# A change to a kernel

A Trainium2 kernel in raw Bass. Each change is traced through the code before it is run; then its result is given, and at the end why.

## The kernel

This version passes the check below. Parts that the changes do not touch are left out, as marked.

~~~python
from contextlib import ExitStack
import numpy as np
import concourse.bass as bass
from concourse import mybir
ALU = mybir.AluOpType
ACT = mybir.ActivationFunctionType
AX = mybir.AxisListType
F32 = mybir.dt.float32
I32 = mybir.dt.int32
P = 128
VOCAB = [1000, 125000, 1000, 12500, 12500, 12500, 1000, 12500, 1000, 1250, 125000, 1250, 1250, 1000,
         1000, 1250, 1000, 1250, 125000, 1000, 1250, 1000, 12500, 1000, 1000, 1000]
NF = len(VOCAB)
D = 64
EW = 128
PR = 32
B = 512
CHUNKS = B // P
HALF = P // 2
TILES = HALF * NF // P
QUARTERS = 4
QB = HALF // QUARTERS
SLOTS = CHUNKS * QUARTERS
SPAN = 6
MAXD = 512
USED = 384
DENSE = 256
H1 = 512
H2 = 256
KZ = PR * PR // P
MOMENTS = PR + 2
KU = USED // P
KD = DENSE // P
EPS = 1e-5
def first_sample(t):
    return P * t // NF
def tiles_of(q):
    end = [-(-(q1 + 1) * QB * NF // P) for q1 in range(QUARTERS)]
    begin = end[q - 1] if q else 0
    return begin, end[q] - begin
def mix_parts(q):
    parts = []
    for t in range(TILES):
        lo = max(q * QB, first_sample(t))
        hi = min((q + 1) * QB, (P * (t + 1) - 1) // NF + 1)
        if lo < hi:
            parts.append((t, lo - first_sample(t), lo - q * QB, hi - lo))
    return parts
PACK = {}
# ... lines 50 to 53 left out
PACKED = max(end for _, end in PACK.values())
PAIR_PACK = {}
# ... lines 56 to 59 left out
PAIR_COLUMNS = max(end for _, end in PAIR_PACK.values())
def tower(nc, table, ids, offs, small, row_w, owner, dense_t, wd_t, pairs, wl, w1, w2, out):
    with ExitStack() as ctx:
        def sb(name, shape, dt=F32):
            return ctx.enter_context(nc.sbuf_tensor(name, shape, dt))
        def psum(name, shape):
            return ctx.enter_context(nc.psum_tensor(name, shape, F32))
        def sem(name):
            return ctx.enter_context(nc.semaphore(name))
        turn_ps = psum("turn_ps", [P, 512])
        quad_ps = psum("quad_ps", [P, 512])
        mix_ps = psum("mix_ps", [P, 512])
        dots_ps = psum("dots_ps", [P, 512])
        proj_ps = psum("proj_ps", [P, 2, 2, 512])
        o_ps = [turn_ps[:], quad_ps[:], mix_ps[:], proj_ps[:, 0, 0, :]]
        bl_ps = dots_ps
        xsum_ps = proj_ps[:, 0, 1, :]
        moment_ps = dots_ps[0:MOMENTS, :]
        dense_ps = [proj_ps[:, 1, 0, :], proj_ps[:, 1, 1, :], dots_ps[:], dots_ps[:]]
        ovar_ps = proj_ps[:, 1, 0, :]
        h1_ps = [dots_ps[:], proj_ps[:, 0, 1, :], proj_ps[:, 1, 1, :], o_ps[0]]
        h2_ps = o_ps[1:3]
        y_ps = o_ps[3][0:1, :]
        ids_sb = sb("ids_sb", [P, CHUNKS * TILES * 2], I32)
        offs_sb = sb("offs_sb", [P, CHUNKS * TILES * 2], I32)
        rows_sb = sb("rows_sb", [P, CHUNKS * TILES * 2], I32)
        e_rows = sb("e_rows", [P, TILES, 2 * D])
        e_unit = sb("e_unit", [P, TILES, 2 * D])
# ... lines 88 to 98 left out
        z_mine = sb("z_mine", [P, CHUNKS, PR + 1, PR])
        moments = sb("moments", [MOMENTS, CHUNKS, 4, PR])
        z_pairs = sb("z_pairs", [P, CHUNKS, 4, KZ, PR])
        small_sb = sb("small_sb", [P, PACKED])
        eye_sb, ws_sb, wsi_sb, gs_sb, gd_sb, bd_sb, gl_sb, bl_sb, b1_sb, b2_sb, w3_sb = (
            small_sb[:, begin:end] for begin, end in PACK.values())
# ... lines 105 to 114 left out
        ones = sb("ones", [P, P])
# ... lines 116 to 132 left out
        x_sq = sb("x_sq", [P, B])
        x_std = sb("x_std", [P, B])
        x_rstd = sb("x_rstd", [P, B])
        x_unit = sb("x_unit", [P, B])
        x_sb = sb("x_sb", [P, B])
        wl_sb = sb("wl_sb", [P, KZ, MAXD])
        wl_mean = sb("wl_mean", [P, KZ])
        w1_sb = sb("w1_sb", [P, KU + KD, H1])
        w1_g = sb("w1_g", [P, KU, H1])
        b1_all = sb("b1_all", [P, H1 // P])
# ... lines 143 to 146 left out
        h1_sum = o_sq
        o_sb = sb("o_sb", [P, KU, B])
        h1_dense = sb("h1_dense", [P, H1 // P, B])
        h1_sb = sb("h1_sb", [P, H1 // P, B])
        h2_sb = sb("h2_sb", [P, H2 // P, B])
        h1_unit = h1_sb
        y_out = sb("y_out", [1, B])
        ids_in, small_in, mixw_in, dense_in = sem("ids_in"), sem("small_in"), sem("mixw_in"), sem("dense_in")
        w1_in, wl_in, w2_in, out_done = sem("w1_in"), sem("wl_in"), sem("w2_in"), sem("out_done")
        pairs_in = sem("pairs_in")
        gathered = [sem(f"gathered{q}") for q in range(QUARTERS)]
        rows_ready = sem("rows_ready")
        consts = sem("consts")
        prep_dve, prep_pe, prep_act = sem("prep_dve"), sem("prep_pe"), sem("prep_act")
        turned, cols_ready, quad_done, var_ready, std_ready, unit_ready = (
            sem(n) for n in ("turned", "cols_ready", "quad_done", "var_ready", "std_ready", "unit_ready"))
        mixed, f_ready, projected, sq_ready, ssq_ready, stdp_ready = (
            sem(n) for n in ("mixed", "f_ready", "projected", "sq_ready", "ssq_ready", "stdp_ready"))
        y_ready, x_placed, dotted, z_saved, z_moved = (
            sem(n) for n in ("y_ready", "x_placed", "dotted", "z_saved", "z_moved"))
        chain = sem("chain")
        prod_done, rstdn_done, rstdp_done = (sem(n) for n in ("prod_done", "rstdn_done", "rstdp_done"))
        xsum_done, xsum_saved, pick_ready, moment_done, moment_saved, moment_ready = (
            sem(n) for n in ("xsum_done", "xsum_saved", "pick_ready", "moment_done", "moment_saved", "moment_ready"))
        o_done, osq_done, ovar_done, ostd_done, o_saved, z_by_act, z_by_dve, x_ready = (
            sem(n) for n in ("o_done", "osq_done", "ovar_done", "ostd_done", "o_saved", "z_by_act", "z_by_dve",
                             "x_ready"))
        bl_done, b1_ready, dense_done, dense_saved, wl_mean_ready, wl_ready, w1_ready, h1_summed = (
            sem(n) for n in ("bl_done", "b1_ready", "dense_done", "dense_saved", "wl_mean_ready", "wl_ready",
                             "w1_ready", "h1_summed"))
        h1_done, h1_ready, h2_done, h2_ready, top_done, y_done = (
            sem(n) for n in ("h1_done", "h1_ready", "h2_done", "h2_ready", "top_done", "y_done"))
        block = ctx.enter_context(nc.Block())
        def slots(eng, stages, extra=()):
            latest = max(late for late, _ in stages)
            extra = dict(extra)
            def slot(chunk, q, s=None):
                for late, stage in stages:
                    if s is None or 0 <= s - late < SLOTS:
                        stage(chunk + (q - late) // QUARTERS, (q - late) % QUARTERS)
                if s in extra:
                    extra[s]()
            peeled = -(-latest // QUARTERS) * QUARTERS
            for s in range(peeled):
                slot(s // QUARTERS, s % QUARTERS, s)
            with eng.Fori(peeled // QUARTERS, CHUNKS) as chunk:
                for q in range(QUARTERS):
                    slot(chunk, q)
            for s in range(SLOTS, SLOTS + latest):
                slot(s // QUARTERS, s % QUARTERS, s)
        def wait(eng, semaphore, count):
            if not isinstance(count, int) or count > 0:
                eng.wait_ge(semaphore, count)
        def move_last(copy, blocks):
            for k, c in blocks:
                last = copy(z_pairs[PR * c:PR * (c + 1), CHUNKS - 1, k, :, :],
                            z_mine[PR * k:PR * (k + 1), CHUNKS - 1, 1 + KZ * c:1 + KZ * (c + 1), :])
            return last
        def move_last_sums(copy):
            for k in range(4):
                last = copy(moments[0:PR, CHUNKS - 1, k, :], z_mine[PR * k:PR * (k + 1), CHUNKS - 1, 0, :])
            return last
        blocks = [(k, c) for k in range(4) for c in range(4)]
        @block.sync
        def _(sp):
            sp.dma_start(ids_sb[:], ids).then_inc(ids_in, 16)
            sp.dma_start(offs_sb[:], offs).then_inc(ids_in, 16)
            sp.dma_start(small_sb[:], small).then_inc(small_in, 16)
            sp.dma_start(wd_sb[:], wd_t).then_inc(dense_in, 16)
            sp.dma_start(dense_sb[:], dense_t).then_inc(dense_in, 16)
            sp.dma_start(row_w_sb[:], row_w).then_inc(mixw_in, 16)
            sp.dma_start(owner_sb[:], owner).then_inc(mixw_in, 16)
            sp.dma_start(w1_sb[:], w1).then_inc(w1_in, 16)
            sp.dma_start(pairs_sb[:], pairs).then_inc(pairs_in, 16)
            sp.dma_start(wl_sb[:], wl).then_inc(wl_in, 16)
            sp.dma_start(w2_sb[:], w2).then_inc(w2_in, 16)
            with sp.Fori(0, CHUNKS - 1) as chunk:
                sp.wait_ge(z_saved, chunk * QUARTERS + QUARTERS)
                for k in range(4):
                    for c in range(4):
                        sp.dma_start(
                            z_pairs[PR * c:PR * (c + 1), bass.ds(chunk, 1), k, :, :],
                            z_mine[PR * k:PR * (k + 1), bass.ds(chunk, 1), 1 + KZ * c:1 + KZ * (c + 1), :],
                        ).then_inc(z_moved, 16)
                    sp.dma_start(moments[0:PR, bass.ds(chunk, 1), k, :],
                                 z_mine[PR * k:PR * (k + 1), bass.ds(chunk, 1), 0, :]).then_inc(z_moved, 16)
            sp.wait_ge(y_done, 1)
            sp.dma_start(out, y_out[:]).then_inc(out_done, 16)
            sp.wait_ge(out_done, 16)
        @block.gpsimd
        def _(pool):
            pool.memset(ones[:], 1.0).then_inc(consts, 1)
            pool.memset(eps[:], EPS).then_inc(consts, 1)
            pool.memset(gram[:], 0.0).then_inc(consts, 1)
            pool.memset(feats[:, :, :, 0], 1.0).then_inc(consts, 1)
            pool.wait_ge(rows_ready, 1)
            for chunk in range(CHUNKS):
                for q in range(QUARTERS):
                    wait(pool, unit_ready, QUARTERS * (chunk - 1) + q + 1)
                    t0, nt = tiles_of(q)
                    for t in range(t0, t0 + nt):
                        for ab in range(2):
                            col = (chunk * TILES + t) * 2 + ab
                            pool.indirect_dma_start(
                                out=e_rows[:, t, D * ab:D * (ab + 1)], out_offset=None, in_=table,
                                in_offset=bass.IndirectOffsetOnAxis(ap=rows_sb[:, col:col + 1], axis=0),
                            ).then_inc(gathered[q], 16)
        @block.tensor
        def _(pe):
            pe.wait_ge(small_in, 16)
            pe.wait_ge(consts, 4)
            pe.wait_ge(prep_dve, 2)
            pe.matmul(quad_ps[:, 0:PR], ones[0:NF, :], wsi_c[:], start=True, stop=True).then_inc(prep_pe, 1)
            pe.transpose(turn_ps[:, 0:D], ws_c[:], eye_sb[0:D, 0:D]).then_inc(prep_pe, 1)
            pe.wait_ge(prep_act, 2)
            pe.matmul(mix_ps[:, 0:D], ws_rows[:].rearrange("p a d -> p (a d)"), ws_rows[:, 0, :], start=True,
                      stop=True).then_inc(prep_pe, 1)
            pe.wait_ge(prep_act, 3)
            pe.transpose(dots_ps[0:D, 0:EW], ws_grows[:], eye_sb).then_inc(prep_pe, 1)
            pe.wait_ge(dense_in, 32)
            pe.wait_ge(prep_dve, 3)
            for j in range(KD):
                mm = pe.matmul(proj_ps[:, 0, 0, :], wd_c[:, j, :], dense_sb[:, j, :], start=(j == 0), stop=(j == KD - 1))
            mm.then_inc(prep_pe, 1)
            pe.wait_ge(prep_act, 6)
            pe.matmul(proj_ps[:, 0, 1, :], ones[:], x_sq[:], start=True, stop=True).then_inc(prep_pe, 1)
            def top_dense(j):
                for c in range(KD):
                    mm = pe.matmul(dense_ps[j], w1_sb[:, KU + c, P * j:P * (j + 1)], dense_sb[:, c, :],
                                   start=(c == 0), stop=(c == KD - 1))
                mm.then_inc(dense_done, 1)
            def top_early():
                pe.wait_ge(w1_in, 16)
                for j in range(H1 // P):
                    for c in range(KU):
                        mm = pe.matmul(bl_ps[:, j:j + 1], w1_sb[:, c, P * j:P * (j + 1)], bl_sb[:, c:c + 1],
                                       start=(c == 0), stop=(c == KU - 1))
                mm.then_inc(bl_done, 1)
                top_dense(0)
                top_dense(1)
                pe.wait_ge(x_ready, 1)
                pe.matmul(xsum_ps, ones[:], x_sb[:], start=True, stop=True).then_inc(xsum_done, 1)
            def top_middle():
                pe.wait_ge(b1_ready, 1)
                pe.wait_ge(xsum_saved, 1)
                top_dense(2)
                pe.wait_ge(dense_saved, 2)
            def top_late():
                pe.wait_ge(dense_saved, 3)
                top_dense(3)
                pe.wait_ge(dense_saved, 4)
                pe.wait_ge(wl_in, 16)
                pe.wait_ge(pick_ready, 1)
                for c in range(KZ):
                    mm = pe.matmul(moment_ps, pick[:, c, :], wl_sb[:, c, :], start=(c == 0), stop=(c == KZ - 1))
                mm.then_inc(moment_done, 1)
                pe.wait_ge(moment_saved, 1)
            def turn(chunk, q):
                t0, nt = tiles_of(q)
                s = chunk * QUARTERS + q
                pe.wait_ge(gathered[q], chunk * (32 * nt) + 32 * nt)
                wait(pe, cols_ready, s)
                for t in range(nt):
                    mm = pe.transpose(turn_ps[:, P * t:P * (t + 1)], e_rows[:, t0 + t, :], eye_sb)
                mm.then_inc(turned, 1)
            def mix(chunk, q):
                s = chunk * QUARTERS + q
                pe.wait_ge(unit_ready, s + 1)
                wait(pe, f_ready, 2 * s)
                for n, (t, lo, at, number) in enumerate(mix_parts(q)):
                    mm = pe.matmul(mix_ps[:, PR * at:PR * (at + number)], e_unit[:, t, :],
                                   mixw_sb[:, t, lo:lo + number, :].rearrange("k b p -> k (b p)"),
                                   start=(n == 0), stop=(n == len(mix_parts(q)) - 1), skip_group_check=True)
                mm.then_inc(mixed, 1)
            def quad(chunk, q):
                _, nt = tiles_of(q)
                s = chunk * QUARTERS + q
                pe.wait_ge(cols_ready, s + 1)
                wait(pe, var_ready, s)
                for t in range(nt):
                    mm = pe.matmul(quad_ps[:, P * t:P * (t + 1)], e_cols[:, q % 2, P * t:P * (t + 1)], gram[:],
                                   start=True, stop=True)
                mm.then_inc(quad_done, 1)
            def dots(chunk, q):
                s = chunk * QUARTERS + q
                pe.wait_ge(y_ready, s + 1)
                pe.wait_ge(x_placed, s + 1)
                wait(pe, z_saved, s)
                for g in range(2 * QB // 4):
                    for k in range(4):
                        f = feats[:, q % 2, 4 * g + k, :]
                        mm = pe.matmul(dots_ps[PR * k:PR * (k + 1), (PR + 1) * g:(PR + 1) * (g + 1)], f[:, 2:PR + 2],
                                       f[:, 0:PR + 1], start=True, stop=True)
                mm.then_inc(dotted, 1)
            def project(chunk, q):
                s = chunk * QUARTERS + q
                wait(pe, y_ready, s - 1)
                for ab in range(2):
                    pe.wait_ge(f_ready, 2 * s + ab + 1)
                    pe.matmul(proj_ps[:, q % 2, ab, :], proj_w[:], f_sb[:, q % 2, ab, :], start=True,
                              stop=True).then_inc(projected, 1)
            def chunks_o(j, first, number):
                for c in range(KZ):
                    pe.matmul(o_ps[j][:, P * first:P * (first + number)], wl_sb[:, c, P * j:P * (j + 1)],
                                   z_pairs[:, first:first + number, :, c, :].rearrange("p s k g -> p (s k) g"),
                                   start=(c == 0), stop=False)
                return pe.matmul(o_ps[j][:, P * first:P * (first + number)], moment_w[:, P * j:P * (j + 1)],
                                 moments[:, first:first + number, :, :].rearrange("p s k g -> p (s k g)"),
                                 start=False, stop=True)
            def early_o(j):
                if j == 0:
                    pe.wait_ge(wl_ready, 1)
                    pe.wait_ge(moment_ready, 1)
                    pe.wait_ge(z_moved, 16 * 20 * (CHUNKS - 1))
                    pe.wait_ge(cols_ready, SLOTS)
                if j == 1:
                    pe.wait_ge(var_ready, SLOTS)
                if j == 2:
                    pe.wait_ge(f_ready, 2 * SLOTS)
                chunks_o(j, 0, CHUNKS - 1)
            slots(pe, [(1, quad), (2, mix), (0, turn), (4, dots), (2, project)],
                  extra=[(1, top_early), (2, top_middle), (3, top_late)] + [(SLOTS + 1, lambda: early_o(0)), (SLOTS + 2, lambda: early_o(1)),
                                                                      (SLOTS + 3, lambda: early_o(2))])
            pe.wait_ge(y_ready, SLOTS)
            chunks_o(3, 0, CHUNKS - 1)
            pe.wait_ge(z_by_act, 1)
            pe.wait_ge(z_by_dve, 1)
            for j in range(MAXD // P):
                chunks_o(j, CHUNKS - 1, 1).then_inc(o_done, 1)
            def add_squares(j):
                pe.wait_ge(osq_done, j + 1)
                return pe.matmul(ovar_ps, ones[:], o_sq[:, j, :], start=(j == 0), stop=(j == MAXD // P - 1))
            for j in range(MAXD // P - 1):
                add_squares(j)
            pe.wait_ge(z_saved, SLOTS)
            pe.wait_ge(w1_ready, 1)
            pe.wait_ge(w2_in, 16)
# ... lines 384 to 391 left out
            for c in range(H1 // P):
                pe.wait_ge(h1_ready, c + 1)
                for j in range(H2 // P):
                    mm = pe.matmul(h2_ps[j], w2_sb[:, c, P * j:P * (j + 1)], h1_sb[:, c, :], start=(c == 0),
# ... lines 396 to 403 left out
        def _(act):
            act.wait_ge(consts, 4)
            act.activation(x_std[:, 0:1], eps[:, 0:1], ACT.Sqrt)
            act.wait_ge(small_in, 16)
            act.wait_ge(prep_pe, 1)
            for half in range(2):
                for ab in range(2):
                    last = act.copy(f_sb[D:D + 1, half, ab, :].rearrange("p (b q) -> p b q", q=PR),
                                    quad_ps[D:D + 1, 0:PR].unsqueeze(1).to_broadcast([1, QB, PR]))
            last.then_inc(prep_act, 1)
            act.wait_ge(prep_pe, 2)
            act.copy(ws_rows[:], turn_ps[:, 0:D].unsqueeze(1).to_broadcast([P, 2, D])).then_inc(prep_act, 1)
            act.activation(ws_grows[:], turn_ps[:, 0:D], ACT.Copy, scale=gs_sb[:, 0:1]).then_inc(prep_act, 1)
            act.wait_ge(prep_pe, 3)
            act.copy(gram[0:D, 0:D], mix_ps[0:D, 0:D])
            act.copy(gram[D:P, D:P], mix_ps[D:P, 0:D]).then_inc(prep_act, 1)
            act.wait_ge(prep_pe, 4)
            act.copy(proj_w[D:D + 1, :], ws_sb[D:D + 1, :])
            act.copy(proj_w[0:D, :], dots_ps[0:D, 0:EW]).then_inc(prep_act, 1)
            act.wait_ge(prep_pe, 5)
            act.activation(x_sq[:], proj_ps[:, 0, 0, :], ACT.Square).then_inc(prep_act, 1)
            act.wait_ge(prep_pe, 6)
            act.activation(x_std[:], proj_ps[:, 0, 1, :], ACT.Sqrt, bias=eps[:, 0:1], scale=1.0 / EW).then_inc(prep_act, 1)
            def square(chunk, q):
                s = chunk * QUARTERS + q
                act.wait_ge(projected, 2 * s + 2)
                wait(act, ssq_ready, s)
                act.activation(y_sq[:].rearrange("p b q -> p (b q)"),
                               proj_ps[:, q % 2, :, :].rearrange("p a n -> p (a n)"), ACT.Square).then_inc(sq_ready, 1)
            def save_cols(chunk, q):
                _, nt = tiles_of(q)
                s = chunk * QUARTERS + q
                act.wait_ge(turned, s + 1)
                wait(act, quad_done, s - 1)
                act.copy(e_cols[:, q % 2, 0:P * nt], turn_ps[:, 0:P * nt]).then_inc(cols_ready, 1)
            def save_f(chunk, q):
                s = chunk * QUARTERS + q
                act.wait_ge(mixed, s + 1)
                wait(act, projected, 2 * s - 2)
                for ab in range(2):
                    act.copy(f_sb[0:D, q % 2, ab, :], mix_ps[D * ab:D * (ab + 1), :]).then_inc(f_ready, 1)
            def root_n(chunk, q):
                s = chunk * QUARTERS + q
                act.wait_ge(var_ready, s + 1)
                act.activation(std_n[:], var_n[:], ACT.Sqrt, bias=eps[:, 0:1], scale=1.0 / EW).then_inc(std_ready, 1)
            def root_p(chunk, q):
                s = chunk * QUARTERS + q
                act.wait_ge(ssq_ready, s + 1)
                act.activation(std_p[:], var_p[:], ACT.Sqrt, bias=eps[:, 0:1], scale=1.0 / PR).then_inc(stdp_ready, 1)
            def place_x(chunk, q):
                s = chunk * QUARTERS + q
                act.wait_ge(x_ready, 1)
                wait(act, dotted, s - 1)
                x = x_sb[:].rearrange("p (s k q a i) -> p s k q a i", s=CHUNKS, k=4, q=QUARTERS, a=2)
                for ab in range(2):
                    src = x[:, bass.ds(chunk, 1), :, q, ab, :].rearrange("p s k i -> p (s i) k")
                    last = act.copy(feats[:, q % 2, QB * ab:QB * (ab + 1), 1].rearrange("p (i k) -> p i k", k=4), src)
                last.then_inc(x_placed, 1)
            def save_z(chunk, q):
                s = chunk * QUARTERS + q
                act.wait_ge(dotted, s + 1)
                n = 2 * QB // 4
                act.copy(z_mine[:, bass.ds(chunk, 1), :, n * q:n * (q + 1)].rearrange("p s c g -> p (s c) g"),
                         dots_ps[:, 0:(PR + 1) * n].rearrange("p (g c) -> p c g", c=PR + 1)).then_inc(z_saved, 1)
            def save_dense(first, number):
                act.wait_ge(b1_ready, 1)
                for j in range(first, first + number):
                    act.wait_ge(dense_done, j + 1)
                    act.activation(h1_dense[:, j, :], dense_ps[j], ACT.Identity,
                                   bias=b1_all[:, j:j + 1]).then_inc(dense_saved, 1)
            def save_xsum():
                act.wait_ge(xsum_done, 1)
                act.copy(moments[PR:PR + 1, :, :, :].rearrange("p s k g -> p (s k g)"),
                         xsum_ps[PR:PR + 1, :]).then_inc(xsum_saved, 1)
            def save_moment_w():
                act.wait_ge(moment_done, 1)
                act.activation(moment_w[:], moment_ps, ACT.Copy, scale=gsi_m[0:MOMENTS, :]).then_inc(moment_saved, 1)
            def gain_wl():
                act.wait_ge(wl_mean_ready, 1)
                for c in range(KZ):
                    last = act.activation(wl_sb[:, c, :], wl_sb[:, c, :], ACT.Identity, bias=wl_bias[:, c:c + 1],
                                          scale=wl_gain[:, c:c + 1])
                last.then_inc(wl_ready, 1)
            def gain_w1():
                for c in range(KU):
                    last = act.activation(w1_g[:, c, :], w1_sb[:, c, :], ACT.Copy, scale=gl_sb[:, c:c + 1])
                last.then_inc(w1_ready, 1)
            slots(act, [(3, square), (3, root_p), (2, save_f), (1, root_n), (0, save_cols), (3, place_x), (4, save_z)],
                  extra=[(1, save_xsum), (2, lambda: save_dense(0, 2)),
                         (3, lambda: (save_dense(2, 2), save_moment_w())), (SLOTS, gain_wl),
                         (SLOTS + 1, gain_w1)])
            act.wait_ge(z_saved, SLOTS)
            move_last(act.copy, blocks[10:]).then_inc(z_by_act, 1)
            for j in range(MAXD // P):
                act.wait_ge(*((o_saved, j + 1) if j < KU else (o_done, j + 1)))
                act.activation(o_sq[:, j, :], o_sb[:, j, :] if j < KU else o_ps[j], ACT.Square).then_inc(osq_done, 1)
            act.wait_ge(ovar_done, 1)
            act.activation(o_std[:], ovar_ps, ACT.Sqrt, bias=eps[:, 0:1], scale=1.0 / MAXD).then_inc(ostd_done, 1)
            for j in range(H1 // P):
                act.wait_ge(h1_summed, j + 1)
                act.activation(h1_sb[:, j, :], h1_sum[:, j, :], ACT.Relu).then_inc(h1_ready, 1)
            for j in range(H2 // P):
                act.wait_ge(h2_done, j + 1)
                act.activation(h2_sb[:, j, :], h2_ps[j], ACT.Relu, bias=b2_sb[:, j:j + 1]).then_inc(h2_ready, 1)
            act.wait_ge(top_done, 1)
            act.copy(y_out[:], y_ps).then_inc(y_done, 1)
        @block.vector
        def _(dve):
            links = [0]
            def link(instruction):
                links[0] += 1
                instruction.then_inc(chain, 1)
                dve.wait_ge(chain, links[0])
            def centre(out, in_, mean, width):
                link(dve.tensor_reduce(mean, in_, AX.X, ALU.add))
                link(dve.tensor_scalar(mean, mean, 1.0 / width, None, ALU.mult))
                return dve.tensor_tensor(out, in_, mean.unsqueeze(2).to_broadcast(list(in_.shape)), ALU.subtract)
            dve.wait_ge(ids_in, 32)
            dve.tensor_tensor(rows_sb[:], ids_sb[:], offs_sb[:], ALU.add).then_inc(rows_ready, 1)
            dve.wait_ge(small_in, 16)
            centre(ws_c[:].unsqueeze(1), ws_sb[0:D, :].unsqueeze(1), ws_mean[:], EW).then_inc(prep_dve, 1)
# ... lines 525 to 527 left out
            dve.memset(var_n[:], 1.0)
            dve.memset(moments[PR:MOMENTS, :, :, :], 1.0)
            dve.wait_ge(mixw_in, 32)
            link(centre(row_w_sb[:], row_w_sb[:], row_w_mean[:], PR))
            wide = [P, TILES, SPAN, PR]
            dve.tensor_tensor(mixw_sb[:], row_w_sb[:].unsqueeze(2).to_broadcast(wide),
                              owner_sb[:].unsqueeze(3).to_broadcast(wide), ALU.mult).then_inc(prep_dve, 1)
            def variance_p(chunk, q):
                s = chunk * QUARTERS + q
                dve.wait_ge(sq_ready, s + 1)
                wait(dve, stdp_ready, s)
                dve.tensor_reduce(var_p[:], y_sq[:], AX.X, ALU.add).then_inc(ssq_ready, 1)
            def variance_n(chunk, q):
                t0, nt = tiles_of(q)
                s = chunk * QUARTERS + q
                dve.wait_ge(quad_done, s + 1)
                wait(dve, std_ready, s)
                dve.wait_ge(gathered[q], chunk * (32 * nt) + 32 * nt)
                dve.tensor_tensor(e_prod[:, 0:2 * nt, :].rearrange("p a d -> p (a d)"), quad_ps[:, 0:P * nt],
                                  e_rows[:, t0:t0 + nt, :].rearrange("p t d -> p (t d)"), ALU.mult).then_inc(prod_done, 1)
                dve.wait_ge(prod_done, s + 1)
                dve.tensor_reduce(var_n[:, 0:2 * nt], e_prod[:, 0:2 * nt, :], AX.X, ALU.add).then_inc(var_ready, 1)
            def norm_p(chunk, q):
                s = chunk * QUARTERS + q
                wide = [P, 2 * QB, PR]
                dve.wait_ge(stdp_ready, s + 1)
                dve.reciprocal(rstd_p[:], std_p[:]).then_inc(rstdp_done, 1)
                dve.wait_ge(rstdp_done, s + 1)
                wait(dve, dotted, s - 1)
                dve.tensor_tensor(feats[:, q % 2, :, 2:PR + 2],
                                  proj_ps[:, q % 2, :, :].rearrange("p a (b q) -> p (a b) q", q=PR),
                                  rstd_p[:].unsqueeze(2).to_broadcast(wide), ALU.mult).then_inc(y_ready, 1)
            def norm_n(chunk, q):
                t0, nt = tiles_of(q)
                s = chunk * QUARTERS + q
                dve.wait_ge(std_ready, s + 1)
                dve.reciprocal(rstd_n[:], std_n[:]).then_inc(rstdn_done, 1)
                dve.wait_ge(rstdn_done, s + 1)
                wait(dve, mixed, s - QUARTERS + 1 + (q < QUARTERS - 1))
                dve.tensor_tensor(e_unit[:, t0:t0 + nt, :].rearrange("p t (a d) -> p (t a) d", d=D),
                                  e_rows[:, t0:t0 + nt, :].rearrange("p t (a d) -> p (t a) d", d=D),
                                  rstd_n[:, 0:2 * nt].unsqueeze(2).to_broadcast([P, 2 * nt, D]),
                                  ALU.mult).then_inc(unit_ready, 1)
            def finish_x():
                dve.wait_ge(prep_act, 7)
                link(dve.reciprocal(x_rstd[:], x_std[:]))
                link(dve.tensor_tensor(x_unit[:], proj_ps[:, 0, 0, :], x_rstd[:], ALU.mult))
                dve.tensor_scalar(x_sb[:], x_unit[:], gd_sb[:, 0:1], bd_sb[:, 0:1], ALU.mult, ALU.add).then_inc(x_ready, 1)
                dve.wait_ge(bl_done, 1)
                dve.tensor_tensor(b1_all[:], bl_ps[:, 0:H1 // P], b1_sb, ALU.add).then_inc(b1_ready, 1)
            def mean_wl():
                dve.wait_ge(wl_in, 16)
                link(dve.tensor_reduce(wl_mean[:], wl_sb[:], AX.X, ALU.add))
                link(dve.tensor_scalar(wl_mean[:], wl_mean[:], -1.0 / MAXD, None, ALU.mult))
                dve.tensor_tensor(wl_bias[:], wl_mean[:], wl_gain[:], ALU.mult).then_inc(wl_mean_ready, 1)
            def choose_moments():
                dve.wait_ge(pairs_in, 16)
                shape = [P, KZ, MOMENTS]
                link(dve.tensor_tensor(pick_p[:], is_p.unsqueeze(1).to_broadcast(shape),
                                       bsi_c.unsqueeze(2).to_broadcast(shape), ALU.mult))
                link(dve.tensor_tensor(pick_c[:], is_c.rearrange("p (k m) -> p k m", m=MOMENTS),
                                       bsi_p.unsqueeze(2).to_broadcast(shape), ALU.mult))
                link(dve.tensor_tensor(pick[:], pick_p[:], pick_c[:], ALU.add))
                link(dve.tensor_tensor(one_w[:], bsi_p, bsi_c, ALU.mult))
                dve.tensor_scalar(pick[:, :, MOMENTS - 1], one_w[:], float(EW), None, ALU.mult).then_inc(pick_ready, 1)
                link(dve.tensor_tensor(wl_gain[:], gsi_p, gsi_c, ALU.mult))
            def centre_moment_w():
                dve.wait_ge(moment_saved, 1)
                link(dve.tensor_reduce(moment_mean[:], moment_w[:], AX.X, ALU.add))
                link(dve.tensor_scalar(moment_mean[:], moment_mean[:], 1.0 / MAXD, None, ALU.mult))
                dve.tensor_scalar(moment_w[:], moment_w[:], moment_mean[:, 0:1], None,
                                  ALU.subtract).then_inc(moment_ready, 1)
            slots(dve, [(3, variance_p), (1, variance_n), (3, norm_p), (1, norm_n)],
                  extra=[(1, finish_x), (2, choose_moments), (3, mean_wl), (SLOTS, centre_moment_w)])
            dve.wait_ge(z_saved, SLOTS)
            move_last_sums(dve.tensor_copy)
            move_last(dve.tensor_copy, blocks[:10]).then_inc(z_by_dve, 1)
            for c in range(KU):
                dve.wait_ge(o_done, c + 1)
                dve.tensor_copy(o_sb[:, c, :], o_ps[c]).then_inc(o_saved, 1)
            dve.wait_ge(ostd_done, 1)
            link(dve.reciprocal(o_rstd[:], o_std[:]))
            for j in range(H1 // P):
                dve.wait_ge(h1_done, j + 1)
                link(dve.tensor_tensor(h1_unit[:, j, :], h1_ps[j], o_rstd[:], ALU.mult))
                dve.tensor_tensor(h1_sum[:, j, :], h1_unit[:, j, :], h1_dense[:, j, :], ALU.add).then_inc(h1_summed, 1)
def kernel(**inputs):
    import concourse.bacc as bacc
    from concourse.bass_utils import run_bass_kernel_spmd
    a = {k: np.asarray(v) for k, v in inputs.items()}
    def by_partition(m):
        return np.ascontiguousarray(m.reshape(-1, P, m.shape[1]).transpose(1, 0, 2))
    def columns(v):
        return np.ascontiguousarray(v.reshape(-1, P).T)
    order = np.arange(B).reshape(CHUNKS, 2, QUARTERS, QB // 4, 4).transpose(0, 4, 2, 1, 3).reshape(-1)
    small = np.zeros((P, PACKED), np.float32)
    def put(name, v):
        begin, end = PACK[name]
        small[:v.shape[0], begin:end] = v
# ... lines 627 to 643 left out
    first = np.array([first_sample(t) for t in range(TILES)])[:, None]
    owner = ((sample - first)[:, :, None] == np.arange(SPAN)).astype(np.float32).transpose(1, 0, 2)
    wl = np.zeros((4, PR, KZ, MAXD), np.float32)
# ... lines 647 to 661 left out
    w1 = a["W_top1"]
# ... lines 663 to 677 left out
    args = [nc.dram_tensor(f"{name}_dram", v.shape, mybir.dt.from_np(v.dtype), kind="ExternalInput").ap()
            for name, v in arrays.items()]
    args.append(nc.dram_tensor("out_dram", (1, B), F32, kind="ExternalOutput").ap())
# ... lines 681 to 686 left out
~~~

## The check

Each version is built for the chip and then run in the instruction-level simulator with its race detector on. The run must end, and the outputs must be finite and agree with the reference within bounds. A version can fail by a data race, a semaphore race, a deadlock, NaN or inf, wrong values, a read of memory that it has not written, or a refusal by the build. The simulator fills memory that was never written with NaN and refuses most reads of bytes that still belong to an earlier tile.

## Change 1, to the kernel above

~~~diff
--- before.py
+++ after.py
@@ -29,6 +29,7 @@
 H2 = 256
 KZ = PR * PR // P
 MOMENTS = PR + 2
+EARLY = 2
 KU = USED // P
 KD = DENSE // P
 EPS = 1e-5
@@ -75,7 +76,7 @@
         bl_ps = dots_ps
         xsum_ps = proj_ps[:, 0, 1, :]
         moment_ps = dots_ps[0:MOMENTS, :]
-        dense_ps = [proj_ps[:, 1, 0, :], proj_ps[:, 1, 1, :], dots_ps[:], dots_ps[:]]
+        dense_ps = [proj_ps[:, 1, 0, :], proj_ps[:, 1, 1, :], dots_ps[:], mix_ps[:]]
         ovar_ps = proj_ps[:, 1, 0, :]
         h1_ps = [dots_ps[:], proj_ps[:, 0, 1, :], proj_ps[:, 1, 1, :], o_ps[0]]
         h2_ps = o_ps[1:3]
@@ -153,7 +154,7 @@
         y_out = sb("y_out", [1, B])
         ids_in, small_in, mixw_in, dense_in = sem("ids_in"), sem("small_in"), sem("mixw_in"), sem("dense_in")
         w1_in, wl_in, w2_in, out_done = sem("w1_in"), sem("wl_in"), sem("w2_in"), sem("out_done")
-        pairs_in = sem("pairs_in")
+        pairs_in, w1_dense_in = sem("pairs_in"), sem("w1_dense_in")
         gathered = [sem(f"gathered{q}") for q in range(QUARTERS)]
         rows_ready = sem("rows_ready")
         consts = sem("consts")
@@ -162,8 +163,8 @@
             sem(n) for n in ("turned", "cols_ready", "quad_done", "var_ready", "std_ready", "unit_ready"))
         mixed, f_ready, projected, sq_ready, ssq_ready, stdp_ready = (
             sem(n) for n in ("mixed", "f_ready", "projected", "sq_ready", "ssq_ready", "stdp_ready"))
-        y_ready, x_placed, dotted, z_saved, z_moved = (
-            sem(n) for n in ("y_ready", "x_placed", "dotted", "z_saved", "z_moved"))
+        y_ready, x_placed, dotted, z_saved, z_moved, z_moved_late = (
+            sem(n) for n in ("y_ready", "x_placed", "dotted", "z_saved", "z_moved", "z_moved_late"))
         chain = sem("chain")
         prod_done, rstdn_done, rstdp_done = (sem(n) for n in ("prod_done", "rstdn_done", "rstdp_done"))
         xsum_done, xsum_saved, pick_ready, moment_done, moment_saved, moment_ready = (
@@ -179,13 +180,13 @@
         block = ctx.enter_context(nc.Block())
         def slots(eng, stages, extra=()):
             latest = max(late for late, _ in stages)
-            extra = dict(extra)
             def slot(chunk, q, s=None):
                 for late, stage in stages:
                     if s is None or 0 <= s - late < SLOTS:
                         stage(chunk + (q - late) // QUARTERS, (q - late) % QUARTERS)
-                if s in extra:
-                    extra[s]()
+                for after, work in extra:
+                    if s == after:
+                        work()
             peeled = -(-latest // QUARTERS) * QUARTERS
             for s in range(peeled):
                 slot(s // QUARTERS, s % QUARTERS, s)
@@ -214,22 +215,29 @@
             sp.dma_start(small_sb[:], small).then_inc(small_in, 16)
             sp.dma_start(wd_sb[:], wd_t).then_inc(dense_in, 16)
             sp.dma_start(dense_sb[:], dense_t).then_inc(dense_in, 16)
+            sp.dma_start(w1_sb[:, KU:KU + KD, :], w1[:, KU:KU + KD, :]).then_inc(w1_dense_in, 16)
             sp.dma_start(row_w_sb[:], row_w).then_inc(mixw_in, 16)
             sp.dma_start(owner_sb[:], owner).then_inc(mixw_in, 16)
-            sp.dma_start(w1_sb[:], w1).then_inc(w1_in, 16)
             sp.dma_start(pairs_sb[:], pairs).then_inc(pairs_in, 16)
-            sp.dma_start(wl_sb[:], wl).then_inc(wl_in, 16)
+            sp.wait_ge(gathered[0], 32 * tiles_of(0)[1])
+            sp.dma_start(w1_sb[:, 0:KU, :], w1[:, 0:KU, :]).then_inc(w1_in, 16)
+            for q in range(1, QUARTERS):
+                sp.wait_ge(gathered[q], 32 * tiles_of(q)[1])
+                begin, end = (q - 1) * KZ // 3, q * KZ // 3
+                sp.dma_start(wl_sb[:, begin:end, :], wl[:, begin:end, :]).then_inc(wl_in, 16)
             sp.dma_start(w2_sb[:], w2).then_inc(w2_in, 16)
-            with sp.Fori(0, CHUNKS - 1) as chunk:
+            def move_z(chunk, semaphore):
                 sp.wait_ge(z_saved, chunk * QUARTERS + QUARTERS)
                 for k in range(4):
+                    mine = z_mine[PR * k:PR * (k + 1), bass.ds(chunk, 1), :, :]
                     for c in range(4):
-                        sp.dma_start(
-                            z_pairs[PR * c:PR * (c + 1), bass.ds(chunk, 1), k, :, :],
-                            z_mine[PR * k:PR * (k + 1), bass.ds(chunk, 1), 1 + KZ * c:1 + KZ * (c + 1), :],
-                        ).then_inc(z_moved, 16)
-                    sp.dma_start(moments[0:PR, bass.ds(chunk, 1), k, :],
-                                 z_mine[PR * k:PR * (k + 1), bass.ds(chunk, 1), 0, :]).then_inc(z_moved, 16)
+                        sp.dma_start(z_pairs[PR * c:PR * (c + 1), bass.ds(chunk, 1), k, :, :],
+                                     mine[:, :, 1 + KZ * c:1 + KZ * (c + 1), :]).then_inc(semaphore, 16)
+                    sp.dma_start(moments[0:PR, bass.ds(chunk, 1), k, :], mine[:, :, 0, :]).then_inc(semaphore, 16)
+            with sp.Fori(0, EARLY) as chunk:
+                move_z(chunk, z_moved)
+            for chunk in range(EARLY, CHUNKS - 1):
+                move_z(chunk, z_moved_late)
             sp.wait_ge(y_done, 1)
             sp.dma_start(out, y_out[:]).then_inc(out_done, 16)
             sp.wait_ge(out_done, 16)
@@ -268,34 +276,32 @@
             for j in range(KD):
                 mm = pe.matmul(proj_ps[:, 0, 0, :], wd_c[:, j, :], dense_sb[:, j, :], start=(j == 0), stop=(j == KD - 1))
             mm.then_inc(prep_pe, 1)
-            pe.wait_ge(prep_act, 6)
-            pe.matmul(proj_ps[:, 0, 1, :], ones[:], x_sq[:], start=True, stop=True).then_inc(prep_pe, 1)
             def top_dense(j):
                 for c in range(KD):
                     mm = pe.matmul(dense_ps[j], w1_sb[:, KU + c, P * j:P * (j + 1)], dense_sb[:, c, :],
                                    start=(c == 0), stop=(c == KD - 1))
                 mm.then_inc(dense_done, 1)
-            def top_early():
+            pe.wait_ge(w1_dense_in, 16)
+            top_dense(0)
+            pe.wait_ge(prep_act, 6)
+            pe.matmul(proj_ps[:, 0, 1, :], ones[:], x_sq[:], start=True, stop=True).then_inc(prep_pe, 1)
+            for j in range(1, H1 // P):
+                top_dense(j)
+            def sum_x():
+                pe.wait_ge(x_ready, 1)
+                pe.matmul(xsum_ps, ones[:], x_sb[:], start=True, stop=True).then_inc(xsum_done, 1)
+                pe.wait_ge(dense_saved, H1 // P)
+            def top_bl():
                 pe.wait_ge(w1_in, 16)
                 for j in range(H1 // P):
                     for c in range(KU):
                         mm = pe.matmul(bl_ps[:, j:j + 1], w1_sb[:, c, P * j:P * (j + 1)], bl_sb[:, c:c + 1],
                                        start=(c == 0), stop=(c == KU - 1))
                 mm.then_inc(bl_done, 1)
-                top_dense(0)
-                top_dense(1)
-                pe.wait_ge(x_ready, 1)
-                pe.matmul(xsum_ps, ones[:], x_sb[:], start=True, stop=True).then_inc(xsum_done, 1)
-            def top_middle():
+                pe.wait_ge(xsum_saved, 1)
+            def weigh_moments():
                 pe.wait_ge(b1_ready, 1)
-                pe.wait_ge(xsum_saved, 1)
-                top_dense(2)
-                pe.wait_ge(dense_saved, 2)
-            def top_late():
-                pe.wait_ge(dense_saved, 3)
-                top_dense(3)
-                pe.wait_ge(dense_saved, 4)
-                pe.wait_ge(wl_in, 16)
+                pe.wait_ge(wl_in, 16 * 3)
                 pe.wait_ge(pick_ready, 1)
                 for c in range(KZ):
                     mm = pe.matmul(moment_ps, pick[:, c, :], wl_sb[:, c, :], start=(c == 0), stop=(c == KZ - 1))
@@ -357,22 +363,27 @@
                 if j == 0:
                     pe.wait_ge(wl_ready, 1)
                     pe.wait_ge(moment_ready, 1)
-                    pe.wait_ge(z_moved, 16 * 20 * (CHUNKS - 1))
+                    pe.wait_ge(z_moved, 16 * 20 * EARLY)
                     pe.wait_ge(cols_ready, SLOTS)
                 if j == 1:
                     pe.wait_ge(var_ready, SLOTS)
                 if j == 2:
                     pe.wait_ge(f_ready, 2 * SLOTS)
-                chunks_o(j, 0, CHUNKS - 1)
+                if j == 3:
+                    pe.wait_ge(y_ready, SLOTS)
+                chunks_o(j, 0, EARLY)
             slots(pe, [(1, quad), (2, mix), (0, turn), (4, dots), (2, project)],
-                  extra=[(1, top_early), (2, top_middle), (3, top_late)] + [(SLOTS + 1, lambda: early_o(0)), (SLOTS + 2, lambda: early_o(1)),
-                                                                      (SLOTS + 3, lambda: early_o(2))])
-            pe.wait_ge(y_ready, SLOTS)
-            chunks_o(3, 0, CHUNKS - 1)
+                  extra=[(1, sum_x), (1, top_bl), (3, weigh_moments), (SLOTS, lambda: early_o(0)),
+                         (SLOTS + 1, lambda: early_o(1)), (SLOTS + 2, lambda: early_o(2)),
+                         (SLOTS + 3, lambda: early_o(3))])
+            pe.wait_ge(z_moved_late, 16 * 20 * (CHUNKS - 1 - EARLY))
+            for j in range(2):
+                chunks_o(j, EARLY, CHUNKS - 1 - EARLY)
             pe.wait_ge(z_by_act, 1)
             pe.wait_ge(z_by_dve, 1)
             for j in range(MAXD // P):
-                chunks_o(j, CHUNKS - 1, 1).then_inc(o_done, 1)
+                first = CHUNKS - 1 if j < 2 else EARLY
+                chunks_o(j, first, CHUNKS - first).then_inc(o_done, 1)
             def add_squares(j):
                 pe.wait_ge(osq_done, j + 1)
                 return pe.matmul(ovar_ps, ones[:], o_sq[:, j, :], start=(j == 0), stop=(j == MAXD // P - 1))
@@ -424,6 +435,9 @@
             act.activation(x_sq[:], proj_ps[:, 0, 0, :], ACT.Square).then_inc(prep_act, 1)
             act.wait_ge(prep_pe, 6)
             act.activation(x_std[:], proj_ps[:, 0, 1, :], ACT.Sqrt, bias=eps[:, 0:1], scale=1.0 / EW).then_inc(prep_act, 1)
+            for j in range(H1 // P):
+                act.wait_ge(dense_done, j + 1)
+                act.copy(h1_dense[:, j, :], dense_ps[j]).then_inc(dense_saved, 1)
             def square(chunk, q):
                 s = chunk * QUARTERS + q
                 act.wait_ge(projected, 2 * s + 2)
@@ -465,12 +479,6 @@
                 n = 2 * QB // 4
                 act.copy(z_mine[:, bass.ds(chunk, 1), :, n * q:n * (q + 1)].rearrange("p s c g -> p (s c) g"),
                          dots_ps[:, 0:(PR + 1) * n].rearrange("p (g c) -> p c g", c=PR + 1)).then_inc(z_saved, 1)
-            def save_dense(first, number):
-                act.wait_ge(b1_ready, 1)
-                for j in range(first, first + number):
-                    act.wait_ge(dense_done, j + 1)
-                    act.activation(h1_dense[:, j, :], dense_ps[j], ACT.Identity,
-                                   bias=b1_all[:, j:j + 1]).then_inc(dense_saved, 1)
             def save_xsum():
                 act.wait_ge(xsum_done, 1)
                 act.copy(moments[PR:PR + 1, :, :, :].rearrange("p s k g -> p (s k g)"),
@@ -485,13 +493,12 @@
                                           scale=wl_gain[:, c:c + 1])
                 last.then_inc(wl_ready, 1)
             def gain_w1():
+                act.wait_ge(w1_in, 16)
                 for c in range(KU):
                     last = act.activation(w1_g[:, c, :], w1_sb[:, c, :], ACT.Copy, scale=gl_sb[:, c:c + 1])
                 last.then_inc(w1_ready, 1)
             slots(act, [(3, square), (3, root_p), (2, save_f), (1, root_n), (0, save_cols), (3, place_x), (4, save_z)],
-                  extra=[(1, save_xsum), (2, lambda: save_dense(0, 2)),
-                         (3, lambda: (save_dense(2, 2), save_moment_w())), (SLOTS, gain_wl),
-                         (SLOTS + 1, gain_w1)])
+                  extra=[(1, save_xsum), (2, gain_w1), (3, save_moment_w), (3, gain_wl)])
             act.wait_ge(z_saved, SLOTS)
             move_last(act.copy, blocks[10:]).then_inc(z_by_act, 1)
             for j in range(MAXD // P):
@@ -501,7 +508,8 @@
             act.activation(o_std[:], ovar_ps, ACT.Sqrt, bias=eps[:, 0:1], scale=1.0 / MAXD).then_inc(ostd_done, 1)
             for j in range(H1 // P):
                 act.wait_ge(h1_summed, j + 1)
-                act.activation(h1_sb[:, j, :], h1_sum[:, j, :], ACT.Relu).then_inc(h1_ready, 1)
+                act.activation(h1_sb[:, j, :], h1_sum[:, j, :], ACT.Relu,
+                               bias=b1_all[:, j:j + 1]).then_inc(h1_ready, 1)
             for j in range(H2 // P):
                 act.wait_ge(h2_done, j + 1)
                 act.activation(h2_sb[:, j, :], h2_ps[j], ACT.Relu, bias=b2_sb[:, j:j + 1]).then_inc(h2_ready, 1)
@@ -532,6 +540,10 @@
             wide = [P, TILES, SPAN, PR]
             dve.tensor_tensor(mixw_sb[:], row_w_sb[:].unsqueeze(2).to_broadcast(wide),
                               owner_sb[:].unsqueeze(3).to_broadcast(wide), ALU.mult).then_inc(prep_dve, 1)
+            dve.wait_ge(prep_act, 7)
+            link(dve.reciprocal(x_rstd[:], x_std[:]))
+            link(dve.tensor_tensor(x_unit[:], proj_ps[:, 0, 0, :], x_rstd[:], ALU.mult))
+            dve.tensor_scalar(x_sb[:], x_unit[:], gd_sb[:, 0:1], bd_sb[:, 0:1], ALU.mult, ALU.add).then_inc(x_ready, 1)
             def variance_p(chunk, q):
                 s = chunk * QUARTERS + q
                 dve.wait_ge(sq_ready, s + 1)
@@ -568,15 +580,11 @@
                                   e_rows[:, t0:t0 + nt, :].rearrange("p t (a d) -> p (t a) d", d=D),
                                   rstd_n[:, 0:2 * nt].unsqueeze(2).to_broadcast([P, 2 * nt, D]),
                                   ALU.mult).then_inc(unit_ready, 1)
-            def finish_x():
-                dve.wait_ge(prep_act, 7)
-                link(dve.reciprocal(x_rstd[:], x_std[:]))
-                link(dve.tensor_tensor(x_unit[:], proj_ps[:, 0, 0, :], x_rstd[:], ALU.mult))
-                dve.tensor_scalar(x_sb[:], x_unit[:], gd_sb[:, 0:1], bd_sb[:, 0:1], ALU.mult, ALU.add).then_inc(x_ready, 1)
+            def sum_b1():
                 dve.wait_ge(bl_done, 1)
                 dve.tensor_tensor(b1_all[:], bl_ps[:, 0:H1 // P], b1_sb, ALU.add).then_inc(b1_ready, 1)
             def mean_wl():
-                dve.wait_ge(wl_in, 16)
+                dve.wait_ge(wl_in, 16 * 3)
                 link(dve.tensor_reduce(wl_mean[:], wl_sb[:], AX.X, ALU.add))
                 link(dve.tensor_scalar(wl_mean[:], wl_mean[:], -1.0 / MAXD, None, ALU.mult))
                 dve.tensor_tensor(wl_bias[:], wl_mean[:], wl_gain[:], ALU.mult).then_inc(wl_mean_ready, 1)
@@ -598,7 +606,7 @@
                 dve.tensor_scalar(moment_w[:], moment_w[:], moment_mean[:, 0:1], None,
                                   ALU.subtract).then_inc(moment_ready, 1)
             slots(dve, [(3, variance_p), (1, variance_n), (3, norm_p), (1, norm_n)],
-                  extra=[(1, finish_x), (2, choose_moments), (3, mean_wl), (SLOTS, centre_moment_w)])
+                  extra=[(1, choose_moments), (1, sum_b1), (3, mean_wl), (SLOTS, centre_moment_w)])
             dve.wait_ge(z_saved, SLOTS)
             move_last_sums(dve.tensor_copy)
             move_last(dve.tensor_copy, blocks[:10]).then_inc(z_by_dve, 1)
~~~

### Trace

1. Diff inventory.
- `EARLY = 2`; `dense_ps[3]` moves from `dots_ps` to `mix_ps`.
- New semaphores `w1_dense_in` and `z_moved_late`; `extra` becomes a scanned list.
- SP: `w1_sb` splits in two, `wl_sb` in three, behind waits on `gathered[q]`; z moves split into chunks 0,1 (`z_moved`) and chunk 2 (`z_moved_late`).
- PE: dense products move to the prologue; extras become `sum_x`, `top_bl`, `weigh_moments`, `early_o(0..3)`; final `chunks_o` ranges change.
- ACT: `h1_dense` is copied in the prologue without bias; `gain_w1` and `gain_wl` come earlier; the `h1_sb` Relu takes `b1_all`.
- DVE: x work moves to the prologue; `sum_b1` and `choose_moments` go to slot 1.

2. `slots`. PE has latest 4, so it peels s=0..3, loops chunks 1..3, and ends with s=16..19. In the loop `s` is None, so `s == after` is false. Keys 1, 3 and 16..19 all occur. ACT keys 1, 2, 3 and DVE keys 1, 3, 16 occur (DVE tail is 16..18). Two entries at key 1 both run, in list order. No extra is dropped.

3. SP loads. Can SP stick at `wait_ge(gathered[0], 32 * nt)`? Pool's chunk-0 wait has count q-3, at most 0, so it is skipped; `rows_ready` needs only ids and offs, already issued. Each quarter posts 2·nt DMAs of 16, which is 32·nt. Could chunk 1's increments stand in for chunk 0's? They follow `unit_ready >= q+1`, and DVE reaches that only after `variance_n` waited for the full 32·nt. The same count therefore always means all of chunk 0.

4. Coverage. `w1_sb` gets 3:5 and 0:3 (KU=3, KD=2). `wl_sb` gets 0:2, 2:5, 5:8, all of KZ=8. The three share `wl_in`, but readers wait for 48, the full sum. `top_dense` reads columns KU.. after `w1_dense_in`; `top_bl` and `gain_w1` read 0:KU after `w1_in`. The host shape of `wl` is partly left out: kernel.

5. PE prologue banks. `top_dense(0)` writes proj[1,0], unused before. Then `prep_act >= 6`, the x-square sum in proj[0,1], and j=1 in proj[1,1], j=2 in `dots_ps`, j=3 in `mix_ps`. Does ACT still read the last two? Its `dots_ps` reads end at `prep_act` 5 and its `mix_ps` reads at 4; the wait for 6 covers both. While ACT drains dense j, PE writes a different bank. DVE's `x_unit` reads proj[0,0], which no dense product touches.

6. Prologue cycle? ACT's four `dense_done` waits come after `prep_act` 7. PE needs only `prep_act` 6 and `w1_dense_in` to issue all four. DVE waits for 7 after its own `prep_dve` increments. No cycle.

7. PE slot 1: quad(0), turn(1), then `sum_x`. It waits `x_ready`, which follows DVE's wait for `prep_act` 7 and its read of proj[0,0]; writing proj[0,1] then is ordered after the x_std read. `dense_saved >= 4` follows, before `bl_ps` overwrites `dots_ps`, before mix(0) at slot 2 overwrites `mix_ps`, and before project(1) at slot 3 overwrites proj[1,*]. `xsum_saved` at the end of `top_bl` covers project(0) at slot 2.

8. Slot 1 elsewhere: ACT root_n(0), save_cols(1), `save_xsum`; DVE variance_n(0), norm_n(0), `choose_moments`, `sum_b1`. ACT waits for `xsum_done`, PE's own step; DVE waits for `bl_done`, which needs `w1_in`, which needs gathers only. `pairs_in` is issued ahead of SP's waits. No ring. The `moments` row-32 write follows DVE's memset through `x_ready`.

9. Slot 3. `weigh_moments` waits `b1_ready` (DVE has read `bl_ps`), 48 and `pick_ready`, then writes `dots_ps`. `gain_wl` now overwrites `wl_sb` much earlier: does it cross the moment matmuls? ACT runs `save_moment_w` first, which waits `moment_done`, set by the last such matmul. DVE's reduction of `wl_sb` is ordered by `wl_mean_ready`. PE then waits `moment_saved` before dots(0) at s=4. DVE's `mean_wl` waits only for loads after its stages. This closes too.

10. A middle trip, s=8: no extra is active and the stages are unchanged. Their first-trip bank predecessors were handled in steps 7 and 9.

11. Tail, s=16: `early_o(0)` needs `wl_ready`, `moment_ready`, `z_moved >= 640`, `cols_ready >= 16`. ACT saved cols 15 at slot 15. DVE reaches `centre_moment_w` after norm_n(15), needing std 16 from ACT slot 16, which needs var 16, from quad(15), already issued. norm_p(13) needs `dotted` 12, from PE slot 15. PE is not needed further. Exactly 2·20 DMAs of 16 give 640.

12. s=17: `var_ready` 16 frees `quad_ps`. s=18: `f_ready` 32 comes from save_f(15) in ACT slot 17. s=19: `y_ready` 16 comes from DVE slot 18, needing `dotted` 14, PE slot 17; it covers ACT's squares too.

13. Late columns. j=0,1 get 0:256, 256:384, 384:512; j=2,3 get 0:256 and 256:512. `start=True` on a later range clears the bank's bits but not data, by the Trainium skill's PSUM page; the earlier ranges are finished groups, so nothing is lost. Chunk 2 is read after `z_moved_late >= 320` (20·16·1); chunk 3 after `z_by_act` and `z_by_dve`.

14. SP `move_z`: sub-slices of `mine` give [32,1,8,32] and [32,1,32], matching their destinations; partition stays in dim 0. Waits 4, 8, then 12 on `z_saved`, which ACT increments after each save. The semaphores do not mix.

15. Values. h1 was relu(unit + dense + b1); the bias now enters in the Relu per column j, with the same partition layout. `b1_all` is written before DVE's later `h1_summed`, which ACT awaits. `h1_dense` is complete by `dense_saved`; DVE's reads follow far later through the ACT chain. `w1_g` is read after `w1_ready`. Lines 384 to 391 are left out: kernel.

16. DVE's `link` count follows tracing order, and all linked code lies outside the loop, so moving the x work keeps the counts exact.

17. Weighing: no fault was found. The riskiest new access is `gain_wl`'s early in-place write of `wl_sb`, closed by `act.wait_ge(moment_done, 1)` just before it; next is `dense_ps[3]` in `mix_ps`, closed by `pe.wait_ge(dense_saved, H1 // P)`. The forecast is a pass.

Verdict before the run: it passes the check (chance of passing: 90 in 100).

### Result

The version passed the check.

## Why change 1 passed

A near version failed with a semaphore race:

~~~text
SemaphoreRace: PE (I-1126) waits for semaphore $135 z_moved >= 640, which can be met by SP (I-94) (incremented it to 16), SP (I-107) (incremented it to 32), SP (I-120) (incremented it to 48), SP (I-133) (incremented it to 64), SP (I-144) (incremented it to 80), SP (I-157) (incremented it to 96), SP (I-170) (incremented it to 112), SP (I-183) (incremented it to 128), SP (I-196) (incremented it to 144), SP (I-209) (incremented it to 160), SP (I-222) (incremented it to 176), SP (I-235) (incremented it to 192), SP (I-248) (incremented it to 208), SP (I-261) (incremented it to 224), SP (I-274) (incremented it to 240), SP (I-287) (incremented it to 256), SP (I-300) (incremented it to 272), SP (I-3 [cut]
~~~

From that version to this one (the hunks that bear on the fault; one other is left out):

~~~diff
--- before.py
+++ after.py
@@ -163,6 +164,6 @@
         mixed, f_ready, projected, sq_ready, ssq_ready, stdp_ready = (
             sem(n) for n in ("mixed", "f_ready", "projected", "sq_ready", "ssq_ready", "stdp_ready"))
-        y_ready, x_placed, dotted, z_saved, z_moved = (
-            sem(n) for n in ("y_ready", "x_placed", "dotted", "z_saved", "z_moved"))
+        y_ready, x_placed, dotted, z_saved, z_moved, z_moved_late = (
+            sem(n) for n in ("y_ready", "x_placed", "dotted", "z_saved", "z_moved", "z_moved_late"))
         chain = sem("chain")
         prod_done, rstdn_done, rstdp_done = (sem(n) for n in ("prod_done", "rstdn_done", "rstdp_done"))
@@ -226,14 +227,16 @@
                 sp.dma_start(wl_sb[:, begin:end, :], wl[:, begin:end, :]).then_inc(wl_in, 16)
             sp.dma_start(w2_sb[:], w2).then_inc(w2_in, 16)
-            with sp.Fori(0, CHUNKS - 1) as chunk:
+            def move_z(chunk, semaphore):
                 sp.wait_ge(z_saved, chunk * QUARTERS + QUARTERS)
                 for k in range(4):
+                    mine = z_mine[PR * k:PR * (k + 1), bass.ds(chunk, 1), :, :]
                     for c in range(4):
-                        sp.dma_start(
-                            z_pairs[PR * c:PR * (c + 1), bass.ds(chunk, 1), k, :, :],
-                            z_mine[PR * k:PR * (k + 1), bass.ds(chunk, 1), 1 + KZ * c:1 + KZ * (c + 1), :],
-                        ).then_inc(z_moved, 16)
-                    sp.dma_start(moments[0:PR, bass.ds(chunk, 1), k, :],
-                                 z_mine[PR * k:PR * (k + 1), bass.ds(chunk, 1), 0, :]).then_inc(z_moved, 16)
+                        sp.dma_start(z_pairs[PR * c:PR * (c + 1), bass.ds(chunk, 1), k, :, :],
+                                     mine[:, :, 1 + KZ * c:1 + KZ * (c + 1), :]).then_inc(semaphore, 16)
+                    sp.dma_start(moments[0:PR, bass.ds(chunk, 1), k, :], mine[:, :, 0, :]).then_inc(semaphore, 16)
+            with sp.Fori(0, EARLY) as chunk:
+                move_z(chunk, z_moved)
+            for chunk in range(EARLY, CHUNKS - 1):
+                move_z(chunk, z_moved_late)
             sp.wait_ge(y_done, 1)
             sp.dma_start(out, y_out[:]).then_inc(out_done, 16)
@@ -361,5 +364,5 @@
                     pe.wait_ge(wl_ready, 1)
                     pe.wait_ge(moment_ready, 1)
-                    pe.wait_ge(z_moved, 16 * 20 * 2)
+                    pe.wait_ge(z_moved, 16 * 20 * EARLY)
                     pe.wait_ge(cols_ready, SLOTS)
                 if j == 1:
@@ -369,16 +372,16 @@
                 if j == 3:
                     pe.wait_ge(y_ready, SLOTS)
-                chunks_o(j, 0, 2)
+                chunks_o(j, 0, EARLY)
             slots(pe, [(1, quad), (2, mix), (0, turn), (4, dots), (2, project)],
                   extra=[(1, sum_x), (1, top_bl), (3, weigh_moments), (SLOTS, lambda: early_o(0)),
                          (SLOTS + 1, lambda: early_o(1)), (SLOTS + 2, lambda: early_o(2)),
                          (SLOTS + 3, lambda: early_o(3))])
-            pe.wait_ge(z_moved, 16 * 20 * (CHUNKS - 1))
+            pe.wait_ge(z_moved_late, 16 * 20 * (CHUNKS - 1 - EARLY))
             for j in range(2):
-                chunks_o(j, 2, CHUNKS - 3)
+                chunks_o(j, EARLY, CHUNKS - 1 - EARLY)
             pe.wait_ge(z_by_act, 1)
             pe.wait_ge(z_by_dve, 1)
             for j in range(MAXD // P):
-                first = CHUNKS - 1 if j < 2 else 2
+                first = CHUNKS - 1 if j < 2 else EARLY
                 chunks_o(j, first, CHUNKS - first).then_inc(o_done, 1)
             def add_squares(j):
~~~

The easiest break is splitting the z move so that `chunks_o(j, 0, EARLY)` starts before chunk 2 has moved. SP issues its moves after only `sp.wait_ge(z_saved, ...)`; it never waits for an earlier move to land. In the near version, one loop over three chunks put all 60 DMAs on `z_moved`, 60·16 = 960 in total, while PE waited for `16 * 20 * 2` = 640. Increments from chunk 2 could therefore fill a count meant for chunks 0 and 1.

The message says exactly that PE's `z_moved >= 640` can be met by many SP increments. Its list is cut, so the particular chunk 2 increment is likely, not shown. The rule comes from the message, and the Trainium skill's DMA page supports it: two DMAs in flight on one semaphore can pass a partial count before the earlier data has landed.

Here `move_z(chunk, z_moved)` runs for chunks 0 and 1 only: 2·20·16 = 640, the semaphore's whole total. Chunk 2 uses `z_moved_late`, total 1·20·16 = 320, which is again the count awaited. The original kernel waited for the full 960, so it was safe too.

On a chip. No chip run of this version is shown, and a pass in the simulator leaves that open.

The trace in hindsight. The forecast was right. Steps 11 and 13 recount 640 and 320 as exact totals, and step 14 adds that the semaphores "do not mix". Together these close the real risk, but the trace never asks what a shared `z_moved` would allow, and step 17 ranks `gain_wl` as riskiest instead. Recounted: 960 before, 640 and 320 now; `wl_in` 48; the pieces 0:2, 2:5, 5:8; `dotted` 12 and 14. Step 10 is thin: it runs no semaphore values for s=8. Steps 4 and 15 name left-out lines for the host shape of `wl` and the `h1` products; the pass in the simulator settles those two for the check.

To carry over. When a consumer is changed to start after only some of the DMAs on a semaphore, check whether later DMAs on it can be in flight before that partial count is met. The wait is sound where its count is the semaphore's full total, or where the later DMAs are ordered after the earlier ones have landed.
